# A change to a kernel

A Trainium2 kernel in raw Bass. Each change is traced through the code before it is run; then its result is given, and at the end why.

## The inputs

From the reference program:

~~~python
kernel_name = 'mk_conv_preact_d4_conv_nhwc128_r2_9071e2'
~~~

The reference program's inputs, by name, type and shape:

~~~text
x: float32 [16, 48, 48, 64]
L0_conv_Wf: float32 [64, 132]
L0_conv_bf: float32 [132]
L0_conv_k0: float32 [3, 3, 1, 64]
L0_conv_k1: float32 [5, 5, 1, 64]
L0_conv_k2: float32 [7, 7, 1, 64]
L0_conv_Wh: float32 [64, 64]
L0_conv_bh: float32 [64]
L0_conv_gamma: float32 [64]
L0_conv_beta: float32 [64]
L0_conv_Wp: float32 [64, 64]
L0_conv_bp: float32 [64]
L1_conv_ln_w: float32 [64]
L1_conv_ln_b: float32 [64]
L1_conv_w1: float32 [512, 64]
L1_conv_w2: float32 [64, 256]
L2_conv_A_kernel: float32 [64, 7, 7]
L2_conv_B_kernel: float32 [64, 7, 7]
L2_conv_gate_A_kernel: float32 [64, 7, 7]
L2_conv_gate_B_kernel: float32 [64, 7, 7]
L2_conv_W_out: float32 [64, 64]
L2_conv_b_out: float32 [64]
L3_conv_kernel: float32 [3, 3, 64, 64]
L3_conv_bias: float32 [64]
L3_conv_offset_w: float32 [3, 3, 64, 18]
L3_conv_offset_b: float32 [18]
~~~

## The kernel

This version passes the check below. Parts that the changes do not touch are left out, as marked.

~~~python
import concourse.bass as bass
from concourse import mybir
from collections import namedtuple
from contextlib import ExitStack
FP32 = mybir.dt.float32
BF16 = mybir.dt.bfloat16
I32 = mybir.dt.int32
U32 = mybir.dt.uint32
ALU = mybir.AluOpType
ACT = mybir.ActivationFunctionType
AX = mybir.AxisListType
B, H, W, C = 16, 48, 48, 64
HW = H * W
PITCH = W + 4
PP = PITCH + W
NR = H // 2
# ... lines 17 to 31 left out
class Link:
    def __init__(self, eng, sem, per):
        self.eng, self.sem, self.per, self.base, self.n = eng, sem, per, 0, 0
    def image(self, index, done=0):
        self.base, self.n = index * self.per, done
    def __call__(self, ins):
        self.n += 1
        ins.then_inc(self.sem, 1)
        self.eng.wait_ge(self.sem, self.base + self.n)
def halves(ap):
    return ap[0:W], ap[PITCH:PP]
def bc(ap, shape, axis):
    return ap.unsqueeze(axis).to_broadcast(shape)
def sems(nc, ctx, names):
    handles = [nc.alloc_semaphore(name=n) for n in names.split()]
    def give_back():
        nc.clear_and_free_semaphores(handles)
        nc.all_engine_barrier()
    ctx.callback(give_back)
    return namedtuple("Semaphores", names)(*handles)
class Tensors:
    def __init__(self, nc, ctx, ins, out):
        def sb(name, shape, dt=FP32):
            return ctx.enter_context(nc.sbuf_tensor(name, shape, dt))
# ... lines 56 to 84 left out
        self.apatch = sb("apatch", [PP, C, 4])
        self.gt = sb("gt", [C, B])
def apv(t, offset, dims):
    return bass.AP(t.tensor, t.offset + offset, dims)
def phase_prep(nc, T):
    I = T.ins
    with ExitStack() as ctx:
        def sb(name, shape, dt=FP32):
            return ctx.enter_context(nc.sbuf_tensor(name, shape, dt))
        S = sems(nc, ctx, "p_load p_taps p_const p_dve p_pe p_zero p_pad p_toep")
# ... lines 95 to 114 left out
        e2 = sb("e2", [128, 256])
# ... lines 116 to 121 left out
        psb = ctx.enter_context(nc.psum_tensor("psb", [128, 8, 128], BF16))
# ... lines 123 to 150 left out
        def _(sp):
# ... lines 152 to 159 left out
            for i in range(7):
                h = (i - 3) % H
                slot, par = ((h - (H - 4)) // 2) % (H // 2), h % 2
                for j in range(7):
                    p = par * PITCH + W - 1 - (j - 3) % W
                    src = I["L2_conv_A_kernel"][:, i, j:j + 1].rearrange("c j -> j c")
                    with nc.allow_non_contiguous_dma(reason="few weights"):
                        sp.dma_start(T.apatch[p:p + 1, :, slot], src).then_inc(S.p_load, 16)
# ... lines 168 to 184 left out
        def _(pool):
            nc.gpsimd.memset(T.apatch[:, :, :], 0.0)
# ... lines 187 to 211 left out
        def _(dve):
            link = Link(dve, S.p_dve, 0)
# ... lines 214 to 251 left out
            link(v.reciprocal(rc1[:, :], sc1[:, :]))
# ... lines 253 to 268 left out
            link(v.reciprocal(rc2[:, :], sc2[:, :]))
            link(v.tensor_scalar(w2s[:, :], w2s[:, :], rc2[:, 0:1], None, ALU.mult))
            quantise(w2s[:, :], e2[0:C, :], w2s[:, :])
# ... lines 272 to 278 left out
            for t in range(2):
                v.tensor_copy(T.wa[:, 128 * t:128 * t + 128], psb[0:C, t, :])
                v.tensor_copy(T.wb1[:, 128 * t:128 * t + 128], psb[:, 2 + t, :])
                v.tensor_copy(T.wb2[:, 128 * t:128 * t + 128], psb[0:C, 4 + t, :])
# ... lines 283 to 285 left out
        def _(pe):
# ... lines 287 to 290 left out
            for t in range(2):
                nc.tensor.transpose(psb[0:C, t, :], wab[:, t, :], T.identb[:, :])
                nc.tensor.transpose(psb[:, 2 + t, :], hm[:, t, :, :].rearrange("p a c -> p (a c)"), T.identb[:, :])
                nc.tensor.transpose(psb[0:C, 4 + t, :], parts[:, 2, t, :], T.identb[:, :])
# ... lines 295 to 297 left out
class GroupNorm:
    def __init__(self, nc, ctx, T, np_, tiles, tag, sq=None):
        def sb(name, shape):
            return ctx.enter_context(nc.sbuf_tensor(tag + name, shape, FP32))
        self.nc, self.T, self.np_, self.tiles = nc, T, np_, tiles
# ... lines 303 to 310 left out
        self.squared, self.reduced, self.summed, self.var, self.rstd = \
            [ctx.enter_context(nc.semaphore(tag + n)) for n in ("squared", "reduced", "summed", "var", "rstd")]
# ... lines 313 to 349 left out
def pair_dma(nc, eng, tile, dram, n, sem, load):
    for h, part in enumerate(halves(tile)):
        side = dram[bass.ds(n, 1), h, :, :, :].rearrange("a w r c -> (a w) r c")
        with nc.allow_non_contiguous_dma(reason="256-byte rows"):
            eng.dma_start(part, side).then_inc(sem, 16) if load else eng.dma_start(side, part).then_inc(sem, 16)
def phase_a(nc, T):
    xd = T.ins["x"].rearrange("b (r h) w c -> b h w r c", h=2)
    qd = T.q.rearrange("b (r h w) c -> b h w r c", h=2, w=W)
    with ExitStack() as ctx:
        def sb(name, shape, dt=FP32):
            return ctx.enter_context(nc.sbuf_tensor("a_" + name, shape, dt))
        QG, CG = 8, 6
        S = sems(nc, ctx, "a_x_in0 a_x_in1 a_x_used a_ones a_xn a_dve a_xt_full a_xt_free a_q_full a_c_full a_q_free a_c_free a_q_ready a_q_out0 a_q_out1")
# ... lines 363 to 374 left out
        def _(sp):
# ... lines 376 to 384 left out
            with sp.Fori(0, B // 2 - 1) as i:
# ... lines 386 to 393 left out
        def _(pool):
# ... lines 395 to 397 left out
            with pool.Fori(0, B) as n:
                gn.pool_rstd(pool, n)
        @block.scalar
        def _(act):
# ... lines 402 to 424 left out
            with act.Fori(0, B // 2 - 1) as i:
# ... lines 426 to 433 left out
        def _(dve):
            link = Link(dve, S.a_dve, 5)
# ... lines 436 to 447 left out
            def copies(n):
                for g in range(NR // CG):
                    dve.wait_ge(S.a_c_full, n * (NR // CG) + g + 1)
                    dst = T.R[:, :, bass.ds(n * NR + CG * g, CG)].rearrange("p c r -> p r c")
                    nc.vector.tensor_copy(dst, psc[g % 2][:, :, :]).then_inc(S.a_c_free, 1)
            normalise(0, 0, 0)
            with dve.Fori(0, B // 2 - 1) as i:
# ... lines 455 to 462 left out
        def _(pe):
            def image(n, u, ahead):
                pe.wait_ge(S.a_xn, n + 1)
                for g in range(NR // 4):
                    pe.wait_ge(S.a_xt_free, n * (NR // 4) + g + 1)
                    for k in range(4):
                        last = nc.tensor.transpose(pst[g % 2][:, k, :], xn[:, u, 4 * g + k, :], T.ident[0:PP, 0:PP])
                    last.then_inc(S.a_xt_full, 1)
                if ahead:
                    gn.pe_sum(pe, n + 1)
                pe.wait_ge(S.a_xt_free, (n + 1) * (NR // 4) + 2)
                for g in range(NR // QG):
                    pe.wait_ge(S.a_q_free, n * (NR // QG) + g + 1)
                    for k in range(QG):
                        last = nc.tensor.matmul(psq[g][:, k, :], xt[:, QG * g + k, :], T.wf[:, 0:C], start=True, stop=True)
                    last.then_inc(S.a_q_full, 1)
                for g in range(NR // CG):
                    pe.wait_ge(S.a_c_free, n * (NR // CG) + g + 1)
                    for k in range(CG):
                        nc.tensor.matmul(psc[g % 2][:, k, 0:C], xm[:, CG * g + k, :], T.wf[:, C:2 * C], start=True, stop=True)
                        last = nc.tensor.matmul(psc[g % 2][:, k, C:C + 4], xt[:, CG * g + k, :], T.wf[:, 2 * C:132], start=True, stop=True)
                    last.then_inc(S.a_c_full, 1)
            gn.pe_sum(pe, 0)
            with pe.Fori(0, B // 2 - 1) as i:
# ... lines 487 to 496 left out
def phase_b(nc, T):
    HALO = 2
    WB = NR + 2 * HALO
    NS = 4
    with ExitStack() as ctx:
        def sb(name, shape, dt=FP32):
            return ctx.enter_context(nc.sbuf_tensor("b_" + name, shape, dt))
        S = sems(nc, ctx, "b_zero b_in0 b_c0 b_c1 b_c2 b_g0 b_g1 b_g2 b_acc b_dve b_t_free b_mean b_ctx b_mir "
# ... lines 505 to 515 left out
        psg = ctx.enter_context(nc.psum_tensor("b_psg", [C, B], FP32))
        block = ctx.enter_context(nc.Block())
        mid = slice(HALO, HALO + NR)
        def steps(eng, body):
            for c in range(NS):
                body(c, c, (True, c >= 1, c >= 2))
            with eng.Fori(1, C // NS) as i:
                for k in range(NS):
                    body(NS * i + k, k, (True, True, True))
            for c in (C, C + 1):
                body(c, c % NS, (False, c == C, True))
        @block.sync
        def _(sp):
            def load(c, k):
                sp.wait_ge(S.b_t_free, c + 1)
                for hi in range(2):
                    src = bass.AP(T.zl0.tensor, T.zl0.offset + ORG + PITCH * (1 - hi) - (W - 1) + c * ZL0, [[1, W], [1, TL0]])
                    sp.dma_start(halves(tt[k])[hi][:, :], src).then_inc(t_in[k], 16)
            sp.wait_ge(S.b_zero, 2 + 3 * NS)
            with sp.Fori(0, C // NS) as i:
# ... lines 536 to 538 left out
        def _(pool):
# ... lines 540 to 543 left out
            with pool.Fori(0, C // 2) as i:
                for k in range(2):
                    c = 2 * i + k
                    pool.wait_ge(S.b_c0, c + 1)
                    src = T.R[:, bass.ds(c, 1), :].rearrange("p a (b r) -> p (a b) r", b=B)
                    nc.gpsimd.tensor_copy(b0[k][:, :, mid], src).then_inc(S.b_in0, 1)
        @block.tensor
        def _(pe):
# ... lines 552 to 556 left out
            def body(c, k, on):
                for l in range(3):
# ... lines 559 to 572 left out
                    if l == 2:
                        pe.wait_ge(S.b_acc, NS + ch)
                        nc.tensor.matmul(psm[:, :, :], T.mirror[:, :], b2[kk][:, :, mid], start=True, stop=True).then_inc(S.b_mir, 1)
# ... lines 576 to 580 left out
            with pe.Fori(1, C // NS) as i:
# ... lines 582 to 587 left out
            for b in range(B):
                last = nc.tensor.matmul(psg[:, b:b + 1], csum[:, :, b], T.onesp[:, 0:1], start=True, stop=True)
            last.then_inc(S.b_ctx, 1)
        @block.scalar
        def _(act):
            act.wait_ge(S.b_zero, 2 + 3 * NS)
            def body(c, k, on):
                for l in range(3):
# ... lines 596 to 600 left out
                    dst = ((b1[kk], b2[kk])[l][:, :, mid] if l < 2 else b3[kk % 2][:, :, :])
                    nc.scalar.activation(dst, ps[l][kk % 2][:, :, :], ACT.Gelu).then_inc((S.b_g0, S.b_g1, S.b_g2)[l], 1)
            steps(act, body)
            act.wait_ge(S.b_ctx, 1)
            nc.scalar.activation(T.gt[:, :], psg[:, :], ACT.Gelu, scale=2.0)
        @block.vector
        def _(dve):
            link = Link(dve, S.b_dve, 4)
            dve.sem_inc(S.b_acc, NS)
            def one(c, k):
                link.image(c)
                rc = T.R[:, bass.ds(c, 1), :].rearrange("p a (b r) -> p (a b) r", b=B)
                gate = [T.R[:, C + l, :].rearrange("p (b r) -> p b r", b=B) for l in range(3)]
                dve.wait_ge(S.b_g2, c + 1)
                nc.vector.tensor_reduce(csum[:, bass.ds(c, 1), :].rearrange("p a b -> p (a b)"), b3[k % 2][:, :, :], AX.X, ALU.add).then_inc(S.b_mean, 1)
                link(nc.vector.tensor_tensor(rc, b1[k][:, :, mid], gate[0], ALU.mult))
                dve.wait_ge(S.b_mir, c + 1)
                link(nc.vector.tensor_tensor(tmp[:, :, :], psm[:, :, :], gate[1], ALU.mult))
                link(nc.vector.tensor_tensor(rc, rc, tmp[:, :, :], ALU.add))
                link(nc.vector.tensor_tensor(tmp[:, :, :], b3[k % 2][:, :, :], gate[2], ALU.mult))
                nc.vector.tensor_tensor(rc, rc, tmp[:, :, :], ALU.add).then_inc(S.b_acc, 1)
            with dve.Fori(0, C // NS) as i:
                for k in range(NS):
                    one(NS * i + k, k)
def phase_c(nc, T):
# ... lines 626 to 629 left out
    with ExitStack() as ctx:
        def sb(name, shape, dt=FP32):
            return ctx.enter_context(nc.sbuf_tensor("c_" + name, shape, dt))
        S = sems(nc, ctx, "c_x_in0 c_x_in1 c_q_in0 c_q_in1 c_ones c_cs c_cs_used c_t_full c_t_free c_gw c_gwc c_gwr c_m_full c_m_free c_xo c_sq "
# ... lines 634 to 652 left out
        def _(sp):
# ... lines 654 to 663 left out
            with sp.Fori(1, B // 2) as i:
# ... lines 665 to 675 left out
        def _(pool):
# ... lines 677 to 680 left out
            def inputs(n):
                pool.wait_ge(S.c_cs_used, n + 1)
                src = T.R[:, :, bass.ds(n * NR, NR)].rearrange("p c r -> p r c")
# ... lines 684 to 689 left out
            with pool.Fori(0, B // 2 - 1) as i:
# ... lines 691 to 697 left out
        def _(pe):
# ... lines 699 to 732 left out
            with pe.Fori(0, B // 2 - 1) as i:
# ... lines 734 to 740 left out
        def _(act):
            act.sem_inc(S.c_t_free, 2)
            act.wait_ge(S.c_ones, 1)
            def first(n, u, turn):
                nc.scalar.activation(gw[0:C, 0:1], T.gt[:, bass.ds(n, 1)], ACT.Copy).then_inc(S.c_gwc, 1)
# ... lines 746 to 757 left out
            with act.Fori(0, B // 2 - 1) as i:
# ... lines 759 to 765 left out
        def _(dve):
            v = nc.vector
            link = Link(dve, S.c_dve, 4)
# ... lines 769 to 800 left out
            with dve.Fori(0, B // 2 - 1) as i:
# ... lines 802 to 812 left out
def phase_l1(nc, T):
    sd, od = (t.rearrange("b (j p) c -> b p j c", p=128) for t in (T.x1, T.x2))
    with ExitStack() as ctx:
        def sb(name, shape, dt=FP32):
            return ctx.enter_context(nc.sbuf_tensor("l_" + name, shape, dt))
        S = sems(nc, ctx, "l_in0 l_in1 l_dve l_xn l_sqh l_var l_rstd l_hq l_ht_full l_tr_free l_tr_full l_ab_full l_relu l_fs l_gs l_g "
# ... lines 819 to 821 left out
        F = 4 * C
# ... lines 823 to 829 left out
        eg = sb("eg", [128, J, F])
# ... lines 831 to 846 left out
        def _(sp):
            def load(n, u):
                with nc.allow_non_contiguous_dma(reason="256-byte rows"):
                    sp.dma_start(xs[:, u, :, :], sd[bass.ds(n, 1), :, :, :].rearrange("a p j c -> (a p) j c")).then_inc(lin[u], 16)
            def store(n, u):
                sp.wait_ge(S.l_x2, n + 1)
                with nc.allow_non_contiguous_dma(reason="256-byte rows"):
                    sp.dma_start(od[bass.ds(n, 1), :, :, :].rearrange("a p j c -> (a p) j c"), xs[:, u, :, :]).then_inc(lout[u], 16)
            load(0, 0)
            load(1, 1)
            with sp.Fori(1, B // 2) as i:
# ... lines 858 to 866 left out
        def _(pool):
            with pool.Fori(0, B) as n:
# ... lines 869 to 872 left out
        def _(pe):
# ... lines 874 to 880 left out
            def image(n, u, ahead):
                for j in range(J):
                    if j % 6 == 0:
                        pe.wait_ge(S.l_tr_free, n * NT + j // 6 + 3)
                    pe.wait_ge(S.l_g, n * J + j + 1)
                    p = pab[j % 3]
                    nc.tensor.matmul(p[:, 0, :], ht[0:C, j, :], T.wa[:, :], start=True, stop=True)
                    nc.tensor.matmul(p[:, 1, :], ht[:, j, :], T.wb1[:, :], start=True, stop=False)
                    nc.tensor.matmul(p[:, 1, :], ht[0:C, j, :], T.wb2[:, :], start=False, stop=True).then_inc(S.l_ab_full, 1)
                if ahead:
                    gn.pe_sum(pe, n + 1)
                pe.wait_ge(S.l_gq, 2 * n + 2)
                for k in range(J // 3):
                    pe.wait_ge(S.l_tr_free, n * NT + J // 6 + k + 1)
                    for t in range(6):
                        last = nc.tensor.transpose(ptr[(u * NT + J // 6 + k) % 2][:, t, :], gq[:, 3 * k + t // 2, 128 * (t % 2):128 * (t % 2) + 128], T.identb[:, :])
                    last.then_inc(S.l_tr_full, 1)
                for k in range(J // 6):
                    pe.wait_ge(S.l_tr_free, n * NT + J // 6 + 2 * k + 4)
                    pe.wait_ge(S.l_o_free, n * (J // 6) + k + 1)
                    for t in range(6):
                        for m in range(6):
                            last = nc.tensor.matmul(pso[(u * (J // 6) + k) % 2][:, t, :], gt[:, 6 * k + t, m % 2, :], T.w2q[:, m // 2, m % 2, :],
                                                    start=(m == 0), stop=(m == 5))
                    last.then_inc(S.l_o_full, 1)
                if ahead:
                    h_transposes(n + 1, 1 - u)
            gn.pe_sum(pe, 0)
            h_transposes(0, 0)
            with pe.Fori(0, B // 2 - 1) as i:
# ... lines 911 to 915 left out
        def _(act):
# ... lines 917 to 924 left out
            def image(n, i, u, ahead):
                for j in range(J):
                    act.wait_ge(S.l_ab_full, n * J + j + 1)
                    act.wait_ge(S.l_g, n * J + j + 1)
                    nc.scalar.activation(ra[:, j % 3, :], pab[j % 3][:, 0, :], ACT.Relu).then_inc(S.l_relu, 1)
                if ahead:
                    act.wait_ge(lin[1 - u], 16 * (i + 1 + u))
                    gn.act_square(act, xs[:, 1 - u, :, :], n + 1)
                act.wait_ge(S.l_fs, n + 1)
                for j in range(J):
                    if ahead and j == 6:
                        square_h(n + 1)
                    last = nc.scalar.activation(g[:, j, :], g[:, j, :], ACT.Copy, scale=fs[:, j:j + 1])
                    if j in (J // 2 - 1, J - 1):
                        last.then_inc(S.l_gs, 1)
                for k in range(J // 3):
                    act.wait_ge(S.l_tr_full, n * NT + J // 6 + k + 1)
                    nc.scalar.activation(gt[:, 3 * k:3 * k + 3, :, :].rearrange("p j a t -> p (j a) t"), ptr[(u * NT + J // 6 + k) % 2][:, :, :], ACT.Copy).then_inc(S.l_tr_free, 1)
                if ahead:
                    h_out(n + 1, 1 - u)
# ... lines 945 to 948 left out
            with act.Fori(0, B // 2 - 1) as i:
# ... lines 950 to 954 left out
        def _(dve):
            v = nc.vector
            link = Link(dve, S.l_dve, 22)
            glink = Link(dve, S.l_gl, 10)
# ... lines 959 to 985 left out
            def h_of(n):
# ... lines 987 to 993 left out
                link(v.reciprocal(fs[:, :], am[:, :]))
# ... lines 995 to 1003 left out
            def g_scale(n):
# ... lines 1005 to 1008 left out
                glink(v.reciprocal(fs[:, :], so[:, :]))
                v.tensor_tensor(fs[:, :], fs[:, :], sx2[:, :], ALU.mult).then_inc(S.l_fs, 1)
            def g_quantised(n):
                for half in range(2):
                    part = slice(J // 2 * half, J // 2 * (half + 1))
                    dve.wait_ge(S.l_gs, 2 * n + half + 1)
                    quantise(glink, g[:, part, :], eg[:, part, :], gq[:, part, :], S.l_gq)
# ... lines 1016 to 1021 left out
            def image(n, i, u, ahead):
                g_of(n)
                if ahead:
                    sums(n + 1, i + u, 1 - u)
                g_scale(n)
                if ahead:
                    normalise(n + 1, 1 - u)
                g_quantised(n)
                if ahead:
                    h_of(n + 1)
                result(n, u)
            sums(0, 0, 0)
            normalise(0, 0)
            h_of(0)
            with dve.Fori(0, B // 2 - 1) as i:
                for u in range(2):
                    image(2 * i + u, i, u, True)
            image(B - 2, B // 2 - 1, 0, True)
            image(B - 1, B // 2 - 1, 1, False)
def phase_d0(nc, T):
    sd = T.x2.rearrange("b (r h w) c -> b h w r c", h=2, w=W)
    with ExitStack() as ctx:
        def sb(name, shape, dt=FP32):
            return ctx.enter_context(nc.sbuf_tensor("n_" + name, shape, dt))
        S = sems(nc, ctx, "n_in0 n_in1 n_used n_zero n_dve n_scaled n_done")
        x_in = (S.n_in0, S.n_in1)
        gn = GroupNorm(nc, ctx, T, PP, NR, "n_gn_")
        xs = sb("xs", [PP, 2, NR, C])
        xa = sb("xa", [PP, 2, NR, C])
        block = ctx.enter_context(nc.Block())
        @block.sync
        def _(sp):
            sp.wait_ge(S.n_zero, 1)
            with sp.Fori(0, B // 2) as i:
                for u in range(2):
                    sp.wait_ge(S.n_used, 2 * i + u + 1)
                    pair_dma(nc, sp, xs[:, u, :, :], sd, 2 * i + u, x_in[u], True)
        @block.gpsimd
        def _(pool):
            nc.gpsimd.memset(xs[:, :, :, :], 0.0).then_inc(S.n_zero, 1)
            with pool.Fori(0, B) as n:
                gn.pool_rstd(pool, n)
        @block.scalar
        def _(act):
            with act.Fori(0, B // 2) as i:
                for u in range(2):
                    act.wait_ge(x_in[u], 32 * (i + 1))
                    gn.act_square(act, xs[:, u, :, :], 2 * i + u)
        @block.vector
        def _(dve):
            link = Link(dve, S.n_dve, 4)
            dve.sem_inc(gn.reduced, 1)
            dve.sem_inc(S.n_used, 2)
            def sums(n, i, u):
                dve.wait_ge(x_in[u], 32 * (i + 1))
                gn.dve_sums(dve, xs[:, u, :, :], n)
            def image(n, i, u, ahead):
                if ahead:
                    sums(n + 1, i + u, 1 - u)
                link.image(n, 3)
                gn.dve_scale(dve, link, n)
                nc.vector.tensor_tensor(xa[:, u, :, :], xs[:, u, :, :], gn.rows(gn.a), ALU.mult).then_inc(S.n_used, 1)
                if ahead:
                    link.image(n + 1)
                    gn.dve_var(dve, link, n + 1)
                dve.wait_ge(S.n_used, n + 3)
                dst = T.R[:, 0:C, bass.ds(n * NR, NR)].rearrange("p c r -> p r c")
                nc.vector.tensor_tensor(dst, xa[:, u, :, :], gn.rows(gn.d), ALU.add).then_inc(S.n_done, 1)
                dve.wait_ge(S.n_done, n + 1)
            link.image(0)
            sums(0, 0, 0)
            gn.dve_var(dve, link, 0)
            with dve.Fori(0, B // 2 - 1) as i:
                for u in range(2):
                    image(2 * i + u, i, u, True)
            image(B - 2, B // 2 - 1, 0, True)
            image(B - 1, B // 2 - 1, 1, False)
        @block.tensor
        def _(pe):
            with pe.Fori(0, B) as n:
                gn.pe_sum(pe, n)
def phase_d(nc, T):
    HL, HRT = 2, 4
    WD = NR + HL + HRT
    AR = 4
# ... lines 1107 to 1113 stand in the diff
        eg = [sb(f"eg{k}", [PP, B, NR]) for k in range(2)]
# ... lines 1115 to 1121 stand in the diff
        psb = [ctx.enter_context(nc.psum_tensor(f"d_psb{k}", [PP, B, NR], FP32)) for k in range(2)]
        psg = [ctx.enter_context(nc.psum_tensor(f"d_psg{k}", [PP, B, NR], FP32)) for k in range(2)]
        psa = [ctx.enter_context(nc.psum_tensor(f"d_psa{k}", [PP, B, AR], FP32)) for k in range(2)]
        block = ctx.enter_context(nc.Block())
        @block.sync
        def _(sp):
            sp.wait_ge(S.d_zero, 2)
            with sp.Fori(0, C // 2) as i:
                for k in range(2):
                    c = 2 * i + k
                    sp.wait_ge(S.d_t_used, c + 1)
                    for hi in range(2):
                        for ver, w0, nw in ((0, 3, W - 6), (1, 0, 3), (2, W - 3, 3)):
                            src = bass.AP(T.zl2.tensor, T.zl2.offset + c * (3 * ZL2) + ver * ZL2 + ORG + PITCH * (1 - hi) - (W - 1) + w0,
                                          [[1, nw], [1, TL2]])
                            dst = halves(tt[k])[hi][w0:w0 + nw, :, :].rearrange("p s t -> p (s t)")
                            sp.dma_start(dst, src).then_inc(t_in[k], 16)
        @block.gpsimd
        def _(pool):
            for k in range(2):
                nc.gpsimd.memset(tt[k][:, :, :], 0.0).then_inc(S.d_zero, 1)
            with pool.Fori(0, C // 2) as i:
                for k in range(2):
                    c = 2 * i + k
                    pool.wait_ge(S.d_t_used, c + 1)
                    src = T.R[:, bass.ds(c, 1), :].rearrange("p a (b r) -> p (a b) r", b=B)
                    nc.gpsimd.tensor_copy(st[k][:, :, HL:HL + NR], src)
                    nc.gpsimd.tensor_copy(st[k][:, :, 0:HL], src[:, :, NR - HL:NR])
                    nc.gpsimd.tensor_copy(st[k][:, :, HL + NR:WD], src[:, :, 0:HRT]).then_inc(S.d_st, 1)
        @block.tensor
        def _(pe):
            pe.sem_inc(S.d_t_used, 2)
            with pe.Fori(0, C // 2) as i:
                for k in range(2):
                    c = 2 * i + k
                    pe.wait_ge(t_in[k], 96 * (i + 1))
                    pe.wait_ge(S.d_st, c + 1)
                    pe.wait_ge(S.d_ps_free, c + 1)
                    for s, ps, r0, nr in ((1, psg, 0, NR), (2, psa, NR - 2, AR), (0, psb, 0, NR)):
                        last = conv_mms(nc, ps[k][:, :, :], lambda off: toeplitz(tt[k][:, s, :], 4 - 2 * off),
                                        lambda off: st[k][:, :, HL + r0 + off:HL + r0 + off + nr], 2)
                        if s:
                            last.then_inc(S.d_conv, 1)
# ... lines 1165 to 1227 stand in the diff
    x3t = T.x3.rearrange("b (j p) c -> b p j c", p=128)
    outd = T.out.rearrange("b h w c -> b (h w) c").rearrange("b (j p) c -> b p j c", p=128)
    tab = [t.rearrange("(y x) k -> x y k", y=H + 1) for t in T.table]
    KK, PAD = 9, W
    NI = J * KK * 2
    NBUF = 2
    with ExitStack() as ctx:
        def sb(name, shape, dt=FP32):
            return ctx.enter_context(nc.sbuf_tensor("e_" + name, shape, dt))
        S = sems(nc, ctx, "e_x2_in e_x3_out e_xr_in e_table e_out e_zero e_dve e_hs e_hs_used e_t_full e_t_free e_m_full e_x3 e_xn "
                          "e_idx e_idx_used e_w e_iota e_sv e_m_free "
                          "e_add e_sum e_g0a e_g0b e_g1a e_g1b e_vw e_v_full e_v_free e_o_full e_o_free e_ot e_xdup e_grid e_sp_go e_pool_go")
        gin = ((S.e_g0a, S.e_g0b), (S.e_g1a, S.e_g1b))
        PARTS = ((0, 4), (4, KK))
        xs = T.R[:, C:C + 4, :].rearrange("p a n -> p (a n)").rearrange("p (r c) -> p r c", c=C)
        hs = sb("hs", [PP, NR, C + 1])
        xn = sb("xn", [PP, NR, 2, C])
        gn = GroupNorm(nc, ctx, T, PP, NR, "e_gn_", sq=xn[:, :, 1, :])
        ht = sb("ht", [C + 1, NR, PP])
        xlr = sb("xlr", [128, PAD + HW + PAD])
        xc = sb("xc", [C + 1, PAD + HW + PAD])
        grid = sb("grid", [128, J, KK, 2])
        ti = sb("ti", [128, J], I32)
        pos = sb("pos", [128, J, KK, 2])
        tf = pos.rearrange("p j k t -> p (j k t)")
        fl = sb("fl", [128, J, KK, 2])
        wf = sb("wf", [128, J, KK, 2])
        wm = pos
        cw = sb("cw", [128, 2, J, KK, 4])
        idf = sb("idf", [128, J, KK])
        idx = sb("idx", [128, 2, J * KK], U32)
        gb = [sb(f"gb{k}", [128, KK * 4, C]) for k in range(NBUF)]
        vw = sb("vw", [128, 4, KK, C])
        sm = sb("sm", [128, KK, C])
        vt = sb("vt", [128, 4, 128])
        vt5 = sb("vt5", [C + 1, 128])
        xr = sb("xr", [128, J, C])
        psx = [ctx.enter_context(nc.psum_tensor(f"e_psx{k}", [128, 512], FP32)) for k in range(2)]
        psv = [ctx.enter_context(nc.psum_tensor(f"e_psv{k}", [128, 4, 128], FP32)) for k in range(2)]
        psw = ctx.enter_context(nc.psum_tensor("e_psw", [128, 2, 128], FP32))
        pso = [ctx.enter_context(nc.psum_tensor(f"e_pso{k}", [128, 6, C], FP32)) for k in range(2)]
        block = ctx.enter_context(nc.Block())
        GT, GM = NR // 4, NR // 8
        XG = 2 * GT + GM + 1
        @block.sync
        def _(sp):
            def first(n, nu):
                pair_dma(nc, sp, xs[:, :, :], x2d, n, S.e_x2_in, True)
                sp.wait_ge(S.e_x3, n + 1)
                sp.sem_inc(S.e_sp_go, 1)
                pair_dma(nc, sp, xs[:, :, :], x3d, n, S.e_x3_out, False)
                sp.wait_ge(S.e_xn, n + 1)
                sp.sem_inc(S.e_sp_go, 1)
                for dy in range(2):
                    for dx in range(2):
                        for h, part in enumerate(halves(xn)):
                            y0 = h - dy + 1
                            dst = tab[nu][1 - dx:1 - dx + W, y0:y0 + 2 * NR - 1:2, (2 * dy + dx) * C:(2 * dy + dx + 1) * C]
                            with nc.allow_non_contiguous_dma(reason="256-byte rows"):
                                sp.dma_start(dst, part[:, :, 0, :]).then_inc(S.e_table, 16)
                sp.wait_ge(S.e_x3_out, 32 * (n + 1))
                sp.sem_inc(S.e_sp_go, 1)
                sp.wait_ge(S.e_table, 128 * (n + 1))
                sp.sem_inc(S.e_sp_go, 1)
                sp.sem_inc(S.e_sv, 1)
            def second(n):
                sp.wait_ge(S.e_ot, n + 1)
                sp.sem_inc(S.e_sp_go, 1)
                with nc.allow_non_contiguous_dma(reason="256-byte rows"):
                    sp.dma_start(outd[bass.ds(n, 1), :, :, :].rearrange("a p j c -> (a p) j c"), xr[:, :, :]).then_inc(S.e_out, 16)
            def residual(n):
                with nc.allow_non_contiguous_dma(reason="256-byte rows"):
                    sp.dma_start(xr[:, :, :], x3t[bass.ds(n, 1), :, :, :].rearrange("a p j c -> (a p) j c")).then_inc(S.e_xr_in, 16)
            sp.sem_inc(S.e_sv, 1)
            sp.wait_ge(S.e_zero, 1)
            def image(n, nu):
                first(n + 1, 1 - nu)
                second(n)
                sp.wait_ge(S.e_out, 16 * (n + 1))
                sp.sem_inc(S.e_sp_go, 1)
                residual(n + 1)
            first(0, 0)
            residual(0)
            with sp.Fori(0, B // 2 - 1) as i:
# ... lines 1312 to 1317 left out
        def _(pool):
# ... lines 1319 to 1328 left out
            def image(n, nu, ahead):
                pool.wait_ge(S.e_idx, n + 1)
                pool.wait_ge(S.e_sv, n + 2)
                pool.sem_inc(S.e_pool_go, 1)
                for j in range(J):
                    k = j % NBUF
                    for part, (q0, q1) in enumerate(PARTS):
                        pool.wait_ge(S.e_vw, 2 * (n * J + j) + 1 + part)
                        pool.sem_inc(S.e_pool_go, 1)
                        for q in range(q0, q1):
                            off = bass.IndirectOffsetOnAxis(ap=idx[:, nu, j * KK + q:j * KK + q + 1], axis=0)
                            nc.gpsimd.indirect_dma_start(gb[k][:, 4 * q:4 * q + 4, :].rearrange("p a c -> p (a c)"), None, T.table[nu], off)\
                                .then_inc(gin[k][part], 16)
                    if ahead and j == 5:
                        gn.pool_rstd(pool, n + 1)
            gn.pool_rstd(pool, 0)
            with pool.Fori(0, B // 2 - 1) as i:
# ... lines 1346 to 1350 left out
        def _(pe):
# ... lines 1352 to 1396 left out
            def image(n, nu, ahead):
                for j in range(J):
                    k = j % 2
                    pe.wait_ge(S.e_sum, n * J + j + 1)
                    pe.wait_ge(S.e_v_free, n * J + j + 1)
                    for q in range(5):
                        nq = min(2, KK - 2 * q)
                        dst = psv[k][:, q, :] if q < 4 else psw[0:C, k, :]
                        last = nc.tensor.transpose(dst, sm[:, 2 * q:2 * q + nq, :].rearrange("p a c -> p (a c)"), T.ident[:, :])
                    last.then_inc(S.e_v_full, 1)
                    if ahead:
                        piece(n + 1, j)
                    pe.wait_ge(S.e_v_free, n * J + j + 3)
                    if j % 6 == 0:
                        pe.wait_ge(S.e_o_free, n * (J // 6) + j // 6 + 1)
                    o = pso[(3 * nu + j // 6) % 2][:, j % 6, :]
                    for q in range(4):
                        nc.tensor.matmul(o, vt[:, q, :], T.wk[:, q, :], start=(q == 0), stop=False)
                    last = nc.tensor.matmul(o, vt5[:, :], T.wk5[:, :], start=False, stop=True)
                    if j % 6 == 5:
                        last.then_inc(S.e_o_full, 1)
            for j in range(J):
                piece(0, j)
            with pe.Fori(0, B // 2 - 1) as i:
# ... lines 1421 to 1425 left out
        def _(act):
# ... lines 1427 to 1429 left out
            def piece(n, j):
                if j == 0:
                    act.wait_ge(S.e_hs_used, n + 1)
                    src = T.R[:, 0:C, bass.ds(n * NR, NR)].rearrange("p c r -> p r c")
# ... lines 1434 to 1447 left out
                if j == 7:
                    for g in range(GT):
                        x = GT + GM + g
                        act.wait_ge(S.e_t_full, n * XG + x + 1)
                        for h in range(2):
                            def at(t, p0, shift, w0, w1):
# ... lines 1454 to 1457 left out
                            nc.scalar.activation(at(xc, 0, 0, 0, W), got(0, 0, W), ACT.Copy)
                            nc.scalar.activation(at(xlr, 0, 1, 0, W - 1), got(0, 0, W - 1), ACT.Copy)
                            last = nc.scalar.activation(at(xlr, C, -1, 1, W), got(C, 1, W), ACT.Copy)
# ... lines 1461 to 1463 left out
            def image(n, nu, ahead):
                for j in range(J):
                    k = j % 2
                    act.wait_ge(S.e_v_full, n * J + j + 3)
                    nc.scalar.activation(vt[:, :, :], psv[k][:, :, :], ACT.Copy)
                    nc.scalar.activation(vt5[0:C, :], psw[0:C, k, :], ACT.Copy).then_inc(S.e_v_free, 1)
                    if ahead:
                        piece(n + 1, j)
            for j in range(J):
                piece(0, j)
            with act.Fori(0, B // 2 - 1) as i:
# ... lines 1475 to 1479 left out
        def _(dve):
            v = nc.vector
            link = Link(dve, S.e_grid, 0)
# ... lines 1483 to 1497 left out
            link = Link(dve, S.e_dve, 18)
# ... lines 1499 to 1543 left out
            def image(n, nu, ahead):
                for j in range(J):
                    k = j % NBUF
                    for part, (k0, k1) in enumerate(PARTS):
                        dve.wait_ge(gin[k][part], (n * (J // NBUF) + j // NBUF + 1) * (k1 - k0) * 16)
                        w = cw[:, nu, j, k0:k1, :]
                        dst = vw[:, :, k0:k1, :].rearrange("p a k c -> p k a c")
                        v.tensor_tensor(dst, gb[k][:, 4 * k0:4 * k1, :].rearrange("p (k a) c -> p k a c", a=4),
                                        bc(w, [128, k1 - k0, 4, C], 3), ALU.mult).then_inc(S.e_vw, 1)
                    dve.wait_ge(S.e_vw, 2 * (n * J + j + NBUF + 1))
                    v.tensor_tensor(vw[:, 0:2, :, :], vw[:, 0:2, :, :], vw[:, 2:4, :, :], ALU.add).then_inc(S.e_add, 1)
                    dve.wait_ge(S.e_v_full, n * J + j + 2)
                    dve.wait_ge(S.e_add, n * J + j + 1)
                    v.tensor_tensor(sm[:, :, :], vw[:, 0, :, :], vw[:, 1, :, :], ALU.add).then_inc(S.e_sum, 1)
                    dve.wait_ge(S.e_sum, n * J + j + 1)
                    if j % 6 == 0 and j:
                        result(n, nu, j // 6 - 1)
                    if ahead:
                        piece(n + 1, 1 - nu, j)
                result(n, nu, J // 6 - 1)
                dve.sem_inc(S.e_ot, 1)
# ... lines 1565 to 1573 left out
            with dve.Fori(0, B // 2 - 1) as i:
# ... lines 1575 to 1578 left out
def build(nc, ins, out):
    with ExitStack() as ctx:
        T = Tensors(nc, ctx, ins, out)
        phase_prep(nc, T)
        with nc.sbuf_tensor("region", [PP, C + 4, B * NR], FP32) as region:
            T.R = region
# ... lines 1585 to 1610 left out
~~~

## The check

Each version is built for the chip and then run in the instruction-level simulator with its race detector on. The run must end, and the outputs must be finite and agree with the reference within bounds. A version can fail by a data race, a semaphore race, a deadlock, NaN or inf, wrong values, a read of memory that it has not written, or a refusal by the build. The simulator fills memory that was never written with NaN and refuses most reads of bytes that still belong to an earlier tile.

## Change 1, to the kernel above

~~~diff
--- before.py
+++ after.py
@@ -1107,7 +1107,7 @@
     with ExitStack() as ctx:
         def sb(name, shape, dt=FP32):
             return ctx.enter_context(nc.sbuf_tensor("d_" + name, shape, dt))
-        S = sems(nc, ctx, "d_zero d_t_in0 d_t_in1 d_t_used d_st d_conv d_ps_free d_e d_bt d_sp d_dve d_at d_ea d_h d_abs d_exp d_exp2")
+        S = sems(nc, ctx, "d_zero d_t_in0 d_t_in1 d_t_used d_st d_conv d_ps_free d_e d_bt d_sp d_dve d_dve2 d_at d_ea d_h d_abs d_exp d_exp2")
         t_in = (S.d_t_in0, S.d_t_in1)
         tt = [sb(f"t{k}", [PP, 3, ND2 * PITCH]) for k in range(2)]
         st = [sb(f"st{k}", [PP, B, WD]) for k in range(2)]
@@ -1115,7 +1115,7 @@
         ea = [sb(f"ea{k}", [PP, B, AR]) for k in range(2)]
         bt = [sb(f"bt{k}", [PP, B, NR]) for k in range(2)]
         ab = [sb(f"ab{k}", [PP, B, NR]) for k in range(2)]
-        at = sb("at", [PP, B, AR])
+        at = [sb(f"at{k}", [PP, B, AR]) for k in range(2)]
         e2 = sb("e2", [PP, B, AR])
         zz = sb("zz", [PP, B, AR])
         c1 = sb("c1", [PP, B, AR])
@@ -1165,63 +1165,74 @@
                     last.then_inc(S.d_conv, 1)
                     pe.wait_ge(S.d_conv, 3 * (c + 1))
                     pe.sem_inc(S.d_t_used, 1)
+        def steps(eng, gates, scan):
+            gates(0, 0)
+            with eng.Fori(0, C // 2 - 1) as i:
+                for k in range(2):
+                    gates(2 * i + k + 1, 1 - k)
+                    scan(2 * i + k, k)
+            gates(C - 1, 1)
+            scan(C - 2, 0)
+            scan(C - 1, 1)
         @block.scalar
         def _(act):
-            with act.Fori(0, C // 2) as i:
-                for k in range(2):
-                    c = 2 * i + k
-                    act.wait_ge(S.d_conv, 3 * c + 1)
-                    act.wait_ge(S.d_h, c + 1)
-                    nc.scalar.activation(eg[k][:, :, :], psg[k][:, :, :], ACT.Exp, scale=-1.0).then_inc(S.d_e, 1)
-                    act.wait_ge(S.d_conv, 3 * c + 2)
-                    nc.scalar.activation(ea[k][:, :, :], psa[k][:, :, :], ACT.Exp, scale=-1.0).then_inc(S.d_e, 1)
-                    act.wait_ge(S.d_at, c + 1)
-                    nc.scalar.activation(e2[:, :, :], at[:, :, :], ACT.Exp, scale=-1.0).then_inc(S.d_ea, 1)
-                    act.wait_ge(S.d_bt, c + 1)
-                    nc.scalar.activation(ab[k][:, :, :], bt[k][:, :, :], ACT.Abs).then_inc(S.d_abs, 1)
-                    act.wait_ge(S.d_abs, c + 1)
-                    nc.scalar.activation(ab[k][:, :, :], ab[k][:, :, :], ACT.Exp, scale=-1.0).then_inc(S.d_exp, 1)
-                    act.wait_ge(S.d_exp, c + 1)
-                    nc.scalar.activation(ab[k][:, :, :], ab[k][:, :, :], ACT.Ln, bias=1.0).then_inc(S.d_sp, 1)
+            def gates(c, k):
+                act.wait_ge(S.d_conv, 3 * c + 1)
+                act.wait_ge(S.d_h, c + 1)
+                nc.scalar.activation(eg[k][:, :, :], psg[k][:, :, :], ACT.Exp, scale=-1.0).then_inc(S.d_e, 1)
+                act.wait_ge(S.d_conv, 3 * c + 2)
+                nc.scalar.activation(ea[k][:, :, :], psa[k][:, :, :], ACT.Exp, scale=-1.0).then_inc(S.d_e, 1)
+            def scan(c, k):
+                act.wait_ge(S.d_at, c + 1)
+                nc.scalar.activation(e2[:, :, :], at[k][:, :, :], ACT.Exp, scale=-1.0).then_inc(S.d_ea, 1)
+                act.wait_ge(S.d_bt, c + 1)
+                nc.scalar.activation(ab[k][:, :, :], bt[k][:, :, :], ACT.Abs).then_inc(S.d_abs, 1)
+                act.wait_ge(S.d_abs, c + 1)
+                nc.scalar.activation(ab[k][:, :, :], ab[k][:, :, :], ACT.Exp, scale=-1.0).then_inc(S.d_exp, 1)
+                act.wait_ge(S.d_exp, c + 1)
+                nc.scalar.activation(ab[k][:, :, :], ab[k][:, :, :], ACT.Ln, bias=1.0).then_inc(S.d_sp, 1)
+            steps(act, gates, scan)
         @block.vector
         def _(dve):
             v = nc.vector
-            link = Link(dve, S.d_dve, 16)
+            link = Link(dve, S.d_dve, 4)
+            slink = Link(dve, S.d_dve2, 12)
             dve.sem_inc(S.d_ps_free, 2)
             dve.sem_inc(S.d_h, 2)
-            with dve.Fori(0, C // 2) as i:
-                for k in range(2):
-                    c = 2 * i + k
-                    link.image(c)
-                    dve.wait_ge(S.d_e, 2 * c + 2)
-                    link(v.tensor_scalar(ea[k][:, :, :], ea[k][:, :, :], 1.0, None, ALU.add))
-                    link(v.reciprocal(ea[k][:, :, :], ea[k][:, :, :]))
-                    ap = T.apatch[:, bass.ds(c, 1), :].to_broadcast([PP, B, AR])
-                    v.tensor_tensor(at[:, :, :], ea[k][:, :, :], ap, ALU.mult).then_inc(S.d_at, 1)
-                    link(v.tensor_scalar(eg[k][:, :, :], eg[k][:, :, :], 1.0, None, ALU.add))
-                    link(v.reciprocal(eg[k][:, :, :], eg[k][:, :, :]))
-                    dve.wait_ge(S.d_conv, 3 * c + 3)
-                    v.tensor_tensor(bt[k][:, :, :], psb[k][:, :, :], eg[k][:, :, :], ALU.mult).then_inc(S.d_bt, 1)
-                    dve.wait_ge(S.d_bt, c + 1)
-                    dve.sem_inc(S.d_ps_free, 1)
-                    dve.wait_ge(S.d_ea, c + 1)
-                    link(v.tensor_scalar(e2[:, :, :], e2[:, :, :], 1.0, None, ALU.add))
-                    link(v.reciprocal(zz[:, :, :], e2[:, :, :]))
-                    link(v.tensor_scalar(c1[:, :, :], zz[:, :, :], -1.0, 1.0, ALU.mult, ALU.add))
-                    link(v.scalar_tensor_tensor(zz[:, :, :], c1[:, :, :], 1.0, zz[:, :, :], ALU.add, ALU.mult))
-                    link(v.tensor_tensor(c1[:, :, :], c1[:, :, :], c1[:, :, :], ALU.mult))
-                    link(v.scalar_tensor_tensor(zz[:, :, :], c1[:, :, :], 1.0, zz[:, :, :], ALU.add, ALU.mult))
-                    link(v.tensor_tensor(c1[:, :, :], c1[:, :, :], c1[:, :, :], ALU.mult))
-                    link(v.scalar_tensor_tensor(zz[:, :, :], c1[:, :, :], 1.0, zz[:, :, :], ALU.add, ALU.mult))
-                    dve.wait_ge(S.d_sp, c + 1)
-                    link(v.scalar_tensor_tensor(bt[k][:, :, :], bt[k][:, :, :], 0.0, ab[k][:, :, :], ALU.max, ALU.add))
-                    link(v.tensor_scalar(bt[k][:, :, :], bt[k][:, :, :], 1e-6, None, ALU.add))
-                    rc = T.R[:, bass.ds(c, 1), :].rearrange("p a (b r) -> p (a b) r", b=B)
-                    mid = slice(AR - 2, NR - 2)
-                    v.tensor_scalar(rc[:, :, mid], bt[k][:, :, mid], 255.0 / 256.0, None, ALU.mult)
-                    link(v.tensor_tensor(rc[:, :, 0:2], bt[k][:, :, 0:2], zz[:, :, 2:4], ALU.mult))
-                    link(v.tensor_tensor(rc[:, :, NR - 2:NR], bt[k][:, :, NR - 2:NR], zz[:, :, 0:2], ALU.mult))
-                    dve.sem_inc(S.d_h, 1)
+            def gates(c, k):
+                link.image(c)
+                dve.wait_ge(S.d_e, 2 * c + 2)
+                link(v.tensor_scalar(ea[k][:, :, :], ea[k][:, :, :], 1.0, None, ALU.add))
+                link(v.reciprocal(ea[k][:, :, :], ea[k][:, :, :]))
+                ap = T.apatch[:, bass.ds(c, 1), :].to_broadcast([PP, B, AR])
+                v.tensor_tensor(at[k][:, :, :], ea[k][:, :, :], ap, ALU.mult).then_inc(S.d_at, 1)
+                link(v.tensor_scalar(eg[k][:, :, :], eg[k][:, :, :], 1.0, None, ALU.add))
+                link(v.reciprocal(eg[k][:, :, :], eg[k][:, :, :]))
+                dve.wait_ge(S.d_conv, 3 * c + 3)
+                v.tensor_tensor(bt[k][:, :, :], psb[k][:, :, :], eg[k][:, :, :], ALU.mult).then_inc(S.d_bt, 1)
+                dve.wait_ge(S.d_bt, c + 1)
+                dve.sem_inc(S.d_ps_free, 1)
+            def scan(c, k):
+                slink.image(c)
+                dve.wait_ge(S.d_ea, c + 1)
+                slink(v.tensor_scalar(e2[:, :, :], e2[:, :, :], 1.0, None, ALU.add))
+                slink(v.reciprocal(zz[:, :, :], e2[:, :, :]))
+                slink(v.tensor_scalar(c1[:, :, :], zz[:, :, :], -1.0, 1.0, ALU.mult, ALU.add))
+                slink(v.scalar_tensor_tensor(zz[:, :, :], c1[:, :, :], 1.0, zz[:, :, :], ALU.add, ALU.mult))
+                slink(v.tensor_tensor(c1[:, :, :], c1[:, :, :], c1[:, :, :], ALU.mult))
+                slink(v.scalar_tensor_tensor(zz[:, :, :], c1[:, :, :], 1.0, zz[:, :, :], ALU.add, ALU.mult))
+                slink(v.tensor_tensor(c1[:, :, :], c1[:, :, :], c1[:, :, :], ALU.mult))
+                slink(v.scalar_tensor_tensor(zz[:, :, :], c1[:, :, :], 1.0, zz[:, :, :], ALU.add, ALU.mult))
+                dve.wait_ge(S.d_sp, c + 1)
+                slink(v.scalar_tensor_tensor(bt[k][:, :, :], bt[k][:, :, :], 0.0, ab[k][:, :, :], ALU.max, ALU.add))
+                slink(v.tensor_scalar(bt[k][:, :, :], bt[k][:, :, :], 1e-6, None, ALU.add))
+                rc = T.R[:, bass.ds(c, 1), :].rearrange("p a (b r) -> p (a b) r", b=B)
+                mid = slice(AR - 2, NR - 2)
+                v.tensor_scalar(rc[:, :, mid], bt[k][:, :, mid], 255.0 / 256.0, None, ALU.mult)
+                slink(v.tensor_tensor(rc[:, :, 0:2], bt[k][:, :, 0:2], zz[:, :, 2:4], ALU.mult))
+                slink(v.tensor_tensor(rc[:, :, NR - 2:NR], bt[k][:, :, NR - 2:NR], zz[:, :, 0:2], ALU.mult))
+                dve.sem_inc(S.d_h, 1)
+            steps(dve, gates, scan)
 def phase_e(nc, T):
     x2d = T.x2.rearrange("b (r h w) c -> b h w r c", h=2, w=W)
     x3d = T.x3.rearrange("b (r h w) c -> b h w r c", h=2, w=W)
~~~

### Trace

1. The hunks in order.
 - Semaphore list: adds `d_dve2`.
 - `at` becomes two tiles, `at[0]` and `at[1]`, each [PP, B, AR]. `e2`, `zz` and `c1` stay single.
 - New `steps(eng, gates, scan)`: the order is skewed so that gates run one channel ahead of scan.
 - ACT: the body is split. `gates` holds the Exps into `eg[k]` and `ea[k]`. `scan` holds the Exp into `e2` and Abs/Exp/Ln on `ab[k]`.
 - DVE: the same split, with `link` at 4 per channel on `d_dve` and `slink` at 12 on `d_dve2`. All SP, PE and Pool lines are unchanged.

2. Index coverage, with C = 64. First comes `gates(0, 0)`. Trip i=0 gives gates(1,1), scan(0,0), gates(2,0), scan(1,1). Trip i=15 gives gates(31,1), scan(30,0), gates(32,0), scan(31,1). The last trip, i=30, gives gates(61,1), scan(60,0), gates(62,0), scan(61,1). The tail is gates(63,1), scan(62,0), scan(63,1). Each channel gets one gates and one scan, and k equals c mod 2 everywhere.

3. Link counts. In gates, the `ea` add and reciprocal and the `eg` add and reciprocal make 4, matching `Link(dve, S.d_dve, 4)`. In scan, eight links run from `e2` through the third `zz` product, then two on `bt` and two on `rc`, making 12, matching `slink`. Channel 30 waits from 120+1 on `d_dve` and from 360+1 on `d_dve2`, each reached only by that chain. Sharing one semaphore would have mixed the counts; two names keep them apart.

4. Does the skew deadlock? ACT gates(c) needs `d_h >= c + 1`. `d_h` starts at 2, so scans 0..c-2 must be done. For gates(1) the need is 2, met by the seed. For gates(31) it is 32, so scans 0..29, and DVE does scan(29) before gates(31). For gates(63) it is 64, so scans 0..61, and DVE has them before gates(63). PE for channel c needs `d_ps_free >= c + 1`, meaning gates 0..c-2 done on DVE. ACT gates(c+1) needs conv c+1, hence gates(c-1), which has passed. DVE gates(c) waits `d_e >= 2c+2`, given by ACT gates(c), which itself waits on nothing later. DVE scan(c) waits `d_ea` and `d_sp` from ACT scan(c), whose needs `d_at >= c+1` and `d_bt >= c+1` come from gates(c). No cycle appears.

5. PSUM. `psg[k]` and `psa[k]` are read by ACT before `d_e` reaches 2c+2, and `psb[k]` is read before `d_bt`. DVE raises `d_ps_free` only after both, so PE's channel c+2 is ordered behind them. The skew leaves this chain whole, and PE's lead over the readers remains two channels.

6. Double-buffered tiles.
 - `at[k]`: DVE gates(c+2) rewrites it after DVE scan(c), which waited `d_ea >= c+1`, so ACT's read is over.
 - `bt[k]`: gates(c+2) follows the `d_sp >= c+1` wait, so Abs is over. The final links of scan(c) also precede it on DVE.
 - `eg[k]` and `ea[k]`: ACT gates(c+2) waits `d_h >= c+3`, so scans through c are done, and gates(c) came earlier still.
 - `ab[k]`: ACT scan(c+2) comes after gates(c+2) on ACT, so scan(c) is done on DVE. For scan(63), writing `ab[1]`, gates(63) already demanded scan(61). These hold.

7. `T.R` channel c is written in DVE scan(c). Pool reads channel c before `d_st`, PE waits on that, and `d_conv` leads through gates(c) to scan(c). Pool's later channels are other rows of the tile, so the order stands.

8. The single `e2`. ACT scan(c) writes it after `act.wait_ge(S.d_at, c + 1)`. DVE scan(c-1) reads and rewrites it in `slink(v.tensor_scalar(e2...` and reads it in `slink(v.reciprocal(zz..., e2...`. Before the change, DVE's channel c `at` write came after the whole of channel c-1, so `d_at` also said that `e2` was free. Now gates(c) comes before scan(c-1) on DVE, so `d_at` says nothing about it. Is there another cover?

9. In the steady state, yes. ACT runs gates(c+1) just before scan(c), and that waits `d_h >= c + 2`, meaning scans 0..c-1 done. At c=1, ACT gates(2) waits 3, so scan(0) is done. At c=30, gates(31) waits 32, so scan(29) is done. At c=62, gates(63) waits 64, so scan(61) is done. For these channels the line in gates closes the hazard.

10. The tail has `scan(C - 2, 0)` followed directly by `scan(C - 1, 1)`, with no gates between.
 - ACT scan(62) writes `e2`, waits `d_bt >= 63` (long met), then `d_abs` and `d_exp` of its own, and issues Ln.
 - ACT scan(63) waits `d_at >= 64`. DVE raises that in gates(63), which is before DVE scan(62) in DVE's program.
 - ACT then writes `e2` for channel 63. No wait asks for `d_h >= 65` or any `d_dve2` value, so nothing orders this write after DVE scan(62)'s add and reciprocal on `e2`.

11. Can the two really meet? Once ACT has finished `ea[1]` of channel 63, DVE must do three 64-element ops, then `eg` add, reciprocal and `bt` over 384 elements each, with linked waits, before scan(62) touches `e2`. Meanwhile ACT does one 64-element Exp and three 384-element activations. By the Trainium skill's ScalarE figures (186 ns + 0.833·N for immediates), these are roughly 240 + 3·506 ns, about 1.8 µs. DVE's six ops are of the same size, so ACT's second `e2` write may even land before DVE reads the first. Then channel 62 would use channel 63's factor. Either way a happens-before detector sees an unordered write against a read and a write.

12. `zz` and `c1` are touched by DVE scans only, in order with links, so they are safe. The added SBUF is 256 bytes per partition. Operands are the same kinds as before. `d_dve2` is allocated with the list and cleared with it. Nothing else is open.

13. Weighing: the only fault found is the `e2` reuse between scan(62) and scan(63). It is missing an ordering edge on every schedule. Wrong values in channel 62 could follow, but the race report should come first. The forecast is a data race on `e2`.

Verdict before the run: it fails with a data race (chance of passing: 4 in 100).

### Result

The version failed with a data race.

~~~text
RaceCondition: Single-core race (core 0)
READ(d_e2) without proper synchronization with prior op WRITE(d_e2) which is Activation instruction #1934, but this READ is only synchronized with Activation instructions through #1930.
Prior Instruction I-6485 : ACT Activation wait:S[d_at]>=64 out=[dt.float32@d_e2_set:[[64, 100], [1, 64]]] in=[dt.float32@d_at1_set:[[64, 100], [1, 64]], 0, -1, 0] func=ActivationFunctionType.Exp  update:S[d_ea]++1
Current Instruction I-6756 : DVE TensorScalarPtr wait:S[d_ea]>=63 out=[dt.float32@d_e2_set:[[64, 100], [1, 64]]] in=[dt.float32@d_e2_set:[[64, 100], [1, 64]], 1] op0=AluOpType.add reverse0=False op1=AluOpType.bypass reverse1=False apply_transpose=False is_tensor_scalar_addr=False is_scalar_tensor_tensor=False is_tensor_tensor_scan=False negate_second_output=False  update:S[d_dve2]++1
~~~

## Trying a fix

Step 10 found it: write I-6485 (#1934, `S[d_at]>=64`) is ACT scan(63); read I-6756 (`S[d_ea]>=63`) is DVE scan(62), synchronized only through #1930. ACT's scan must wait for the previous DVE scan; `d_h >= c + 2` supplies that for every channel, tail included.

~~~diff
--- before.py
+++ after.py
@@ -1185,4 +1185,5 @@
             def scan(c, k):
                 act.wait_ge(S.d_at, c + 1)
+                act.wait_ge(S.d_h, c + 2)
                 nc.scalar.activation(e2[:, :, :], at[k][:, :, :], ACT.Exp, scale=-1.0).then_inc(S.d_ea, 1)
                 act.wait_ge(S.d_bt, c + 1)
~~~

`d_h` starts at 2 and DVE scan(62) raises it to 65 after its linked `e2` operations, so ACT scan(63) cannot write early. Channel 0 needs only the seed; elsewhere ACT gates(c+1) already asked for the same count. DVE scan(62) needs only ACT scan(62), so no cycle forms. No memory is added. A hidden later fault is the remaining, small risk. Chance of passing: 95 in 100.

The patched version passed the check.

The run confirms that the added wait removes the race and brings no deadlock; it was not made on a chip. The patch cures the fault. "elsewhere ACT gates(c+1) already asked for the same count" is false at channel 63, where no gates(64) exists. "must wait for the previous DVE scan" asks too much: that scan's reciprocal is the last reader of `e2`. Given up is the overlap of ACT scan(63) with the rest of DVE scan(62).

## Why change 1 failed

The rule that decides the case comes from the message: an access needs synchronisation with the prior access to the same bytes by another engine, where at least one of the two is a write. A wait on `d_at` gives that for `e2` only while DVE writes `at` after the previous channel's last use of `e2`. The old order of DVE's body supplied this, and the skew took it away.

A chip would be exposed too, since the Trainium skill's overview says that engines run in parallel and synchronise only through semaphores. Channel 62 could take channel 63's factor (not run).

The trace in hindsight. The forecast of a data race on `e2` was right, and steps 8 to 10 decided it: the old cover is lost, the steady state has another, and the tail has none. The recount holds: 4 links in gates, 12 in scan, and `d_h >= 65` as the value that means scan(62) done. The race report bears out step 11 on the missing order; whether channel 62's values come out wrong was not shown. The patched version's pass supports the closings of steps 4 to 7, with one more wait in ACT's scan. These steps did not rest on left-out lines.

To carry over. When a loop is skewed so that one stage runs a channel ahead, check each single-buffered tile in the tail separately: back-to-back late stages there lose the wait that the interleaved early stage supplied in the steady state.
